# A change to a kernel

A Trainium2 kernel in raw Bass. Each change is traced through the code before it is run; then its result is given, and at the end why.

## The inputs

From the reference program:

~~~python
kernel_name = 'mk_xattn_seq_d2_seqx_r8_8b004c'
~~~

The reference program's inputs, by name, type and shape:

~~~text
x: float32 [4, 256, 160]
ctx_2048: float32 [4, 1601, 256]
fside_Bx4x4_0: float32 [4, 4, 4]
fside_S_0: float32 [256]
L0_xattn_w_q: float32 [160, 160]
L0_xattn_w_k: float32 [256, 160]
L0_xattn_w_v: float32 [256, 160]
L0_xattn_w_k_ip: float32 [256, 160]
L0_xattn_w_v_ip: float32 [256, 160]
L0_xattn_w_out: float32 [160, 160]
L0_xattn_b_out: float32 [160]
L1_xattn_W_q: float32 [160, 160]
L1_xattn_W_k: float32 [256, 160]
L1_xattn_W_v: float32 [256, 160]
L1_xattn_W_k_ip: float32 [256, 160]
L1_xattn_W_v_ip: float32 [256, 160]
L1_xattn_W_out: float32 [160, 160]
L1_xattn_b_out: float32 [160]
~~~

## The kernel

This version passes the check below. Parts that the changes do not touch are left out, as marked.

~~~python
from contextlib import ExitStack
import numpy as np
import concourse.bass as bass
from concourse import mybir
F32 = mybir.dt.float32
BF16 = mybir.dt.bfloat16
F16 = mybir.dt.float16
U32 = mybir.dt.uint32
ALU = mybir.AluOpType
ACT = mybir.ActivationFunctionType
AX = mybir.AxisListType
P = 128
B, S, D, C = 4, 256, 160, 256
H, DH = 20, 8
TOK = 1601
IP = (8, 4)
TXT = (TOK - IP[0], TOK - IP[1])
NT = (TOK + P - 1) // P
NPAD = NT * P
NK = 1600
PAIRS = H // 2
G = B * PAIRS
NH = S // P
U = B * NH
VW = (9, 13)
# ... lines 26 to 32 stand in the diff
EPS = 1e-12
NEG = -10000.0
SEM_SCALE = 0.5
SHIFT = (0.0, 14 * float(np.log(2.0)) / SCALE)
KSEG = ((0, 0, 128, 0, 0), (1, 0, 32, 0, 16), (1, 32, 96, 1, 0))
KREST = 2 * D - 2 * P
def build(nc, x, ctx_in, bbox, spatial, w, consts, out):
    top = ExitStack()
    with top:
# ... lines 42 to 48 stand in the diff
        ps_y = top.enter_context(nc.psum_tensor("ps_y", [P, 2, 512], F32))
        ps_t = top.enter_context(nc.psum_tensor("ps_t", [P, 2, 512], F32))
        ps_v = top.enter_context(nc.psum_tensor("ps_v", [P, 512], F32))
        ps_n = top.enter_context(nc.psum_tensor("ps_n", [P, 512], F32))
        banks = [ps_x[:, 0], ps_x[:, 1], ps_y[:, 0], ps_y[:, 1], ps_t[:, 0], ps_t[:, 1], ps_v[:, :], ps_n[:, :]]
        K = dict(
            ident=sbuf("ident", [P, P], F32), identb=sbuf("identb", [P, P], BF16), fold=sbuf("fold", [P, 2 * VW[0]], F32),
            xq=sbuf("xq", [P, U, D], F32),
            ipT=sbuf("ipT", [P, 2, B, IP[0]], F32),
            eh=sbuf("eh", [P, B, NT, XW], F16), el=sbuf("el", [P, B, NT, XW], F16),
            inv=sbuf("inv", [P, 3, B], F32),
# ... lines 60 to 66 stand in the diff
                n = IP[layer]
                L = dict(
                    parts=(sbuf(f"qp0_{layer}", [P, 3, U * P], BF16, st), sbuf(f"qp1_{layer}", [D - P, 3, U * P], BF16, st)),
                    kq_loaded=[st.enter_context(nc.semaphore(f"kq_loaded_{m}_{layer}")) for m in range(RING)],
                    sent=[st.enter_context(nc.semaphore(f"sent_{m}_{layer}")) for m in range(2)],
                    wo=(sbuf(f"wo0_{layer}", [P, D], F32, st), sbuf(f"wo1_{layer}", [D - P, D], F32, st)),
                    bv=tuple(sbuf(f"bv{i}_{layer}", [b - a, B, D], F32, st) for i, (a, b) in enumerate(token_rows(layer))),
# ... lines 74 to 79 left out
                if not layer:
# ... lines 81 to 83 left out
                    with ExitStack() as first:
                        e32 = sbuf("e32", [P, NT, C], F32, first)
                        ctx_loaded = first.enter_context(nc.semaphore("ctx_loaded"))
                        queries(nc, K, L, 0, banks, w, consts, KS[0], QS[0], (x, ctx_in, e32, ctx_loaded, bbox))
                        prepare(nc, K, L, banks, ctx_in, w, e32, ctx_loaded, KS, QS, VS)
                else:
                    queries(nc, K, L, 1, banks, w, consts, KS[1], QS[1], None, spatial)
                attend(nc, K, L, layer, KS[layer], QS[layer], VS, ps_x, ps_y, ps_t, ps_v, ps_n)
                close(nc, K, L, layer, banks, out if layer else None)
# ... lines 93 to 101 stand in the diff
    n = o % RING
    loaded = L["kq_loaded"][n]
# ... lines 104 to 116 stand in the diff
    with ExitStack() as st:
        def sbuf(name, shape, dt):
            return st.enter_context(nc.sbuf_tensor(name, shape, dt))
        def sem(name):
            return st.enter_context(nc.semaphore(name))
        LAST = TOK - P * (NT - 1)
        TR, KI, KC = (NT + 1) // 2, 10, 400
# ... lines 124 to 137 left out
        weights_in, init = sem("weights_in"), sem("init")
        pool_init = sem("pool_init")
        filled = [sem(f"filled_{n}") for n in range(8)]
        freed = [sem(f"freed_{n}") for n in range(8)]
        ip_done, k0_done, k1_done, k2_done = sem("ip_done"), sem("k0_done"), sem("k1_done"), sem("k2_done")
        k_sent = sem("k_sent")
        amax_done, amax_all, bits = sem("amax_done"), sem("amax_all"), sem("bits")
        vh_done = sem("vh_done")
        centred, exp_done, sm_step = sem("centred_0"), sem("exp_done_p"), sem("sm_step")
        smax = K["res"][:, RR * KC:RR * KC + U * H]
        ssum = K["n2"][:].rearrange("p g h -> p (g h)")[:, 0:U * H]
        eh_done, el_done = sem("eh_done"), sem("el_done")
# ... lines 150 to 152 left out
        with nc.Block() as block:
            @block.sync
            def _(sp):
                def load(b):
                    src = ctx_in[b] if isinstance(b, int) else ctx_in[bass.ds(b, 1)].rearrange("a t c -> (a t) c")
                    sp.dma_start(e32[:, 0:NT - 1, :], src[0:P * (NT - 1)].rearrange("(t p) c -> p t c", p=P)).then_inc(ctx_loaded, 16)
                    sp.dma_start(e32[0:LAST, NT - 1, :], src[P * (NT - 1):TOK]).then_inc(ctx_loaded, 16)
                def send(b):
                    if isinstance(b, int) and b == B - 1:
                        sp.wait_ge(k_sent, 16 * SENDS * (B - 1))
                        sp.wait_ge(pool_init, 6)
                        load_pair(sp, K, L, 0, KS[0], QS[0], 0, 0, first=True)
                    for m, r0, rows, l, h0 in KSEG:
                        sp.wait_ge(k2_done, KI * b + 4 * (m + 1))
                        sp.wait_ge(init, 1)
                        for part in range(3):
                            dst = KS[l][h0:h0 + rows // DH, bass.ds(b, 1), part]
                            sp.dma_start(dst, kp[r0:r0 + rows, m, part, :]).then_inc(k_sent, 16)
                    sp.wait_ge(k2_done, KI * (b + 1))
                    sp.wait_ge(init, 1)
                    for j in range(2):
                        for part in range(3):
                            dst = KS[1][H - KREST // DH:H, bass.ds(b, 1), part].rearrange("h b d (g j k) -> h b d g j k", j=2, k=KC)[:, :, :, :, j]
                            src = kp[KREST * j:KREST * (j + 1), 2, part, 0:2 * KC].rearrange("p (g k) -> p g k", k=KC)
# ... lines 177 to 200 left out
            def _(pe):
                def batch(b, first):
# ... lines 203 to 207 left out
                    for n in range(TR):
                        ps = bank(n)
# ... lines 210 to 215 left out
                    for n in range(KI):
# ... lines 217 to 221 left out
                        ps = bank(TR + n)
# ... lines 223 to 232 left out
                    for t in range(NT):
                        n = TR + KI + t
                        ps = bank(n)
# ... lines 236 to 242 left out
            def copy_transposed(eng, copy, b, n):
                nt = 2 if n < TR - 1 else 1
                eng.wait_ge(filled[n], fills(b, n))
                src = banks[n][:, 0:nt * 2 * P].rearrange("p (t c q) -> p c t q", t=nt, c=2)
                dst = ctxT[:, :, 2 * n * P:(2 * n + nt) * P].rearrange("p c (t q) -> p c t q", t=nt)
# ... lines 248 to 258 left out
            def _(act):
                def batch(b, first):
                    for n in range(TR) if first else (1, 3, 4, 5):
                        copy_transposed(act, nc.scalar.copy, b, n)
                    if first:
                        act.wait_ge(centred, 1)
                        nc.scalar.activation(L["sc"][:], L["sc"][:], ACT.Exp).then_inc(exp_done, 1)
                    if not first:
                        act.wait_ge(k_sent, 16 * SENDS * b)
                    for n in range(KI):
                        m, kc = n // 4, n % 4
                        act.wait_ge(filled[(TR + n) % 8], fills(b, TR + n))
                        nc.scalar.copy(kp[:, m, 0, kc * KC:(kc + 1) * KC], banks[(TR + n) % 8][:, 0:KC]).then_inc(k0_done, 1)
                        if n == 3:
                            act.wait_ge(bits, 6 * (b + 1))
                            scale = scales[:, 0:1].bitcast(F32)
                            act.wait_ge(init, 3)
                            for t0, t1, rows in ((0, NT - 1, P), (NT - 1, NT, TXT[1] - P * (NT - 1))):
                                nc.scalar.activation(context_part(K["eh"], rows, b, t0, t1), e32[0:rows, t0:t1, :], ACT.Copy,
                                                     scale=scale[0:rows]).then_inc(eh_done, 1)
                    act.wait_ge(pool_init, 4)
# ... lines 280 to 282 left out
                    for t in range(NT):
                        n = TR + KI + t
                        act.wait_ge(filled[n % 8], fills(b, n))
                        rows = min(P, TXT[0] - t * P)
                        nc.scalar.copy(vaug[0:rows, :, t, :, 0:DH], banks[n % 8][0:rows, 0:D].rearrange("p (g i d) -> p g i d", g=PAIRS, i=2))
                        rows = min(P, TXT[1] - t * P)
# ... lines 289 to 295 left out
            def _(pool):
                nc.gpsimd.memset(vaug[:], 0.0)
                nc.gpsimd.memset(vcut[:], 0.0).then_inc(pool_init, 1)
                pool.wait_ge(pool_init, 1)
                for l, ones in ((0, vaug[:, :, :, :, DH]), (1, vcut[:, :, 0, :, :, DH])):
                    rows = TXT[l] - P * (NT - 1)
                    nc.gpsimd.memset(ones[:, :, 0:NT - 1], 1.0)
                    last = nc.gpsimd.memset(ones[0:rows, :, NT - 1], 1.0)
                last.then_inc(pool_init, 3)
                pool.wait_ge(amax_done, 1)
                nc.gpsimd.partition_all_reduce(amax[:, 3:4], amax[:, 2:3], P, bass.bass_isa.ReduceOp.max).then_inc(amax_all, 1)
                def batch(b):
                    pool.wait_ge(amax_done, b + 2)
                    nc.gpsimd.partition_all_reduce(amax[:, 1:2], amax[:, 0:1], P, bass.bass_isa.ReduceOp.max).then_inc(amax_all, 1)
                def last_parts(b):
                    for n in range(KI):
                        m, kc = n // 4, n % 4
                        k1 = kp[:, m, 1, kc * KC:(kc + 1) * KC]
                        k2 = kp[:, m, 2, kc * KC:(kc + 1) * KC]
                        pool.wait_ge(k1_done, KI * b + n + 1)
                        nc.gpsimd.tensor_tensor(k2, rem[:, n % RR, :], k1, ALU.subtract).then_inc(k2_done, 1)
# ... lines 317 to 326 stand in the diff
                    last_parts(b)
            @block.vector
            def _(dve):
                nc.vector.memset(K["eh"][:, :, NT - 1, :], 0.0).then_inc(init, 2)
                nc.vector.memset(K["el"][:, :, NT - 1, :], 0.0).then_inc(init, 1)
                nc.vector.memset(expo[:, 0:1], 118.0)
                dve.wait_ge(weights_in, 64)
                nc.vector.tensor_reduce(amax[:, 2:3], wv[:, :, D:2 * D], AX.XY, ALU.max, apply_absolute_value=True).then_inc(amax_done, 1)
                dve.wait_ge(init, 3)
                nc.vector.tensor_copy(K["identb"][:], K["ident"][:]).then_inc(init, 1)
# ... lines 337 to 343 left out
                def batch(b, first):
# ... lines 345 to 351 left out
                    nc.vector.tensor_reduce(amax[:, 0:1], e32[:], AX.XY, ALU.max, apply_absolute_value=True).then_inc(amax_done, 1)
                    for n in range(KI):
                        m, kc = n // 4, n % 4
                        k0 = kp[:, m, 0, kc * KC:(kc + 1) * KC]
                        k1 = kp[:, m, 1, kc * KC:(kc + 1) * KC]
# ... lines 357 to 360 left out
                        nc.vector.tensor_tensor(r, banks[(TR + n) % 8][:, 0:KC], k0, ALU.subtract).then_inc(freed[(TR + n) % 8], 1)
                        dve.wait_ge(freed[(TR + n) % 8], fills(b, TR + n))
                        nc.vector.tensor_copy(k1, r).then_inc(k1_done, 1)
# ... lines 364 to 385 left out
                        if n in (5, 6):
                            t0, t1, rows = ((0, NT - 1, P), (NT - 1, NT, TXT[1] - P * (NT - 1)))[n - 5]
                            dve.wait_ge(eh_done, 2 * b + n - 4)
                            nc.vector.scalar_tensor_tensor(out=context_part(K["el"], rows, b, t0, t1), in0=e32[0:rows, t0:t1, :],
                                                           scalar=scales[0:rows, 0:1].bitcast(F32),
                                                           in1=context_part(K["eh"], rows, b, t0, t1), op0=ALU.mult, op1=ALU.subtract).then_inc(el_done, 1)
                    if first:
                        dve.wait_ge(exp_done, 1)
                        link(normalise(nc.vector, link, L, 0, None, ssum))
                    for t in range(NT):
                        n = TR + KI + t
                        rows = min(P, TXT[1] - t * P)
# ... lines 398 to 407 left out
def queries(nc, K, L, layer, banks, w, consts, KS, QS, first, spatial=None):
    with ExitStack() as st:
        def sbuf(name, shape, dt):
            return st.enter_context(nc.sbuf_tensor(f"{name}_{layer}", shape, dt))
        def sem(name):
            return st.enter_context(nc.semaphore(f"{name}_{layer}"))
# ... lines 414 to 416 left out
        CH = ((0, P), (P, D))
# ... lines 418 to 424 left out
        r = (sbuf("qr0", [P, U * P], F32), sbuf("qr1", [R1, U * P], F32))
        wki, wvi = sbuf("wki", [P, 2, D], F32), sbuf("wvi", [P, 2, D], F32)
        bias = sbuf("bias", [P, D], F32)
        mask_k = (sbuf("mask_k0", [P, W], F32), sbuf("mask_k1", [R1, W], F32))
        mask_v = tuple(sbuf(f"mask_v{i}", [b - a, D], F32) for i, (a, b) in enumerate(RC))
        ip_rep = sbuf("ip_rep", [P, 2, B, W], F32)
# ... lines 431 to 436 stand in the diff
        bv_made, bv_done, sc_made = sem("bv_made"), sem("bv_done"), sem("sc_made")
        if first:
            x, ctx_in, e32, ctx_loaded, bbox = first
            tokens = sbuf("tokens", [B * IP[0], C], F32)
            boxes = sbuf("boxes", [P, B, 4, 4], F32)
            grid = sbuf("grid", [P, 1 + NH], F32)
# ... lines 443 to 445 left out
            boxes_in, dve_step, zeroed = sem("boxes_in"), sem("mask_step"), sem("zeroed")
            first_in, ip_turned, ip_out = sem("first_in"), sem("ip_turned"), sem("ip_out")
        NLOAD = 7 + len(RC) + (NH + 1 if layer else 0)
        if layer:
            sq, ones = sbuf("sq", [P, 2, B, n], F32), sbuf("ones", [P, P], F32)
            sq_done, sq_made = sem("sq_done"), sem("sq_made")
        with nc.Block() as block:
            @block.sync
            def _(sp):
                def load(dst, src, signal=loaded):
                    sp.dma_start(dst, src).then_inc(signal, 16)
# ... lines 457 to 479 left out
                load(bias[:], w["bo"][layer].partition_broadcast(P))
                if first:
                    load(boxes[:].rearrange("p b m c -> p (b m c)"), bbox.rearrange("b m c -> (b m c)").partition_broadcast(P), boxes_in)
                    load(grid[:], consts["grid"], boxes_in)
                    load(K["fold"][:], consts["fold"], boxes_in)
                if layer:
# ... lines 486 to 496 stand in the diff
            @block.tensor
            def _(pe):
                if first:
                    pe.wait_ge(first_in, 16 * (3 + B))
# ... lines 501 to 513 left out
                for m, (c0, c1) in enumerate(CH):
                    for h in range(2):
                        ps = banks[4 + 2 * m + h][0:c1 - c0, :]
                        pe.matmul(ps, w0[:, c0:c1], xT0[:, h * 512:(h + 1) * 512], start=True, stop=False)
                        pe.matmul(ps, w1[:, c0:c1], xT1[:, h * 512:(h + 1) * 512], start=False, stop=True).then_inc(made, 1)
                pe.wait_ge(loaded, 16 * NLOAD)
# ... lines 520 to 547 left out
            def _(act):
                if first:
                    act.wait_ge(ip_turned, 1)
                    nc.scalar.copy(K["ipT"][:].rearrange("p c b n -> p (c b n)"), banks[7][:, 0:2 * B * IP[0]]).then_inc(ip_out, 1)
                act.wait_ge(turned, 1)
                for h in range(2):
                    nc.scalar.copy(xT0[:, h * 512:(h + 1) * 512], banks[h]).then_inc(xT_done, 1)
                for m in range(2):
                    for h in range(2):
                        act.wait_ge(made, 2 * m + h + 1)
                        nc.scalar.copy(qT[m][0:(P, R1)[m], h * 512:(h + 1) * 512], banks[4 + 2 * m + h][0:(P, R1)[m], :]).then_inc(q_done, 1)
                act.wait_ge(kip_made, 1)
                if layer:
                    act.wait_ge(sq_made, 1)
                    nc.scalar.copy(L["token_sq"][:].rearrange("p b n -> p (b n)"), banks[0][:, P:P + B * n])
                for i, (a, b) in enumerate(CH):
                    nc.scalar.copy(kip[i][:].rearrange("p b n -> p (b n)"), banks[i][0:b - a, 0:B * n]).then_inc(kip_out, 1)
                for u in range(U):
                    act.wait_ge(sc_made, u + 1)
# ... lines 567 to 572 stand in the diff
                for r0 in range(R1, P, R1):
                    nc.gpsimd.memset(qT[1][r0:r0 + R1, :], 0.0).then_inc(padded, 1)
                    nc.gpsimd.memset(bk[1][r0:r0 + R1].rearrange("p b h n -> p (b h n)"), 0.0).then_inc(padded, 1)
                pool.wait_ge(padded, 4 * (P // R1 - 1))
                pool.wait_ge(loaded, 16 * NLOAD)
                if first:
# ... lines 579 to 590 left out
            def _(dve):
# ... lines 592 to 607 left out
                dve.wait_ge(loaded, 16 * NLOAD)
                dve.wait_ge(kip_out, 2)
                for i in range(2):
                    rows = CH[i][1] - CH[i][0]
# ... lines 612 to 621 left out
                if first:
# ... lines 623 to 628 left out
                    for h in range(NH):
# ... lines 630 to 636 left out
                        link(vec.tensor_scalar(L["mask"][:, h:U:NH, 0, 0:4], covered[:].unsqueeze(2).to_broadcast([P, B, 4]), NEG, None, ALU.mult))
def attend(nc, K, L, layer, KS, QS, VSs, ps_x, ps_y, ps_t, ps_v, ps_n):
    with ExitStack() as st:
        def sbuf(name, shape, dt):
            return st.enter_context(nc.sbuf_tensor(f"{name}_{layer}", shape, dt))
        def sem(name):
# ... lines 643 to 649 stand in the diff
        pe32 = sbuf("pe32", [P, 2 - layer, NT, 2 * S], F32)
        if layer:
            ph = sbuf("ph", [P, 2, NT, 2 * S], F16)
            pl = sbuf("pl", [P, 2, NT, 2 * S], F16)
# ... lines 654 to 660 stand in the diff
        mp = sbuf("mp", [P, 2, 4, 2], BF16)
        ready = sem("ready")
        kq_loaded = L["kq_loaded"]
        v_loaded = [sem(f"v_loaded_{n}") for n in range(2)]
        chunk_made, chunk_max = sem("chunk_made"), sem("chunk_max")
        m1, m2, m3, m_parts = sem("m1"), sem("m2"), sem("m3"), sem("m_parts")
        m_turned, m_rows = sem("m_turned"), sem("m_rows")
        st_made, exp_done = sem("st_made"), sem("exp_done")
        if layer:
            half_done, low_done, norm_made, norm_out = sem("half_done"), sem("low_done"), sem("norm_made"), sem("norm_out")
# ... lines 671 to 685 stand in the diff
        def uses(k, o, n):
            return (4 // n) * k + o // n + 1
        def steps(eng, step):
            for s in range(-2, 2):
                step(0, s)
            with eng.Fori(0, (G - 4) // 4, 1) as k:
# ... lines 692 to 695 left out
        def has(k, o, d):
            return not isinstance(k, int) or 0 <= o + d < G
        with nc.Block() as block:
            @block.sync
            def _(sp):
# ... lines 701 to 707 stand in the diff
                    s = 4 * k + o
                    if not isinstance(s, int) or s >= 2:
                        sp.wait_ge(v_placed if layer else acc_made, s - 1)
                        sp.wait_ge(ready, 2)
                    src = VS[bass.ds(k + o // B, 1), o % B].rearrange("g p n -> (g p) n" if layer else "g p t n -> (g p) (t n)")
                    sp.dma_start(vb[:, o % 2].rearrange("p c t i n -> p (c t i n)"), src).then_inc(v_loaded[o % 2], 16)
# ... lines 714 to 716 left out
                sp.wait_ge(L["sent"][1], 16 * 6)
# ... lines 718 to 720 left out
                with sp.Fori(1, G // 4, 1) as k:
                    for o in range(4):
                        load_v(k, o - 3)
                        load(k, o)
                for s in range(G - 3, G):
                    load_v(0, s)
                if not layer:
                    sp.wait_ge(L["v1_sent"], 16 * B)
# ... lines 729 to 763 stand in the diff
                    if layer or not has(k, o, -2):
# ... lines 765 to 785 stand in the diff
                    s, n = 4 * k + o, (o - 1) % 2
# ... lines 787 to 793 stand in the diff
                            last = pe.matmul(ps_v[r0:r0 + cols, 0:S], vb[:, n, 0, t, i, :], pe32[:, n, t, i * S:(i + 1) * S],
                                             start=(t < 2), stop=(t >= NT - 2))
                    if tiles[-1] == NT - 1:
                        last.then_inc(acc_made, 1)
                def unit(k, o, q):
                    s, n = 4 * k + o, (o - 1) % 2
                    hh, t = q // NT, q % NT
                    if t == 0:
                        at_least(pe, norm_out, 4 * (s - 1) + hh - 1)
# ... lines 803 to 809 stand in the diff
                    ps = (ps_v, ps_n)[hh % 2][:, 0:cols + C]
                    pe.matmul(ps, hi, eh, start=(t == 0), stop=False)
                    pe.matmul(ps, hi, el, start=False, stop=False)
                    last = pe.matmul(ps, lo, eh, start=False, stop=(t == NT - 1))
# ... lines 814 to 832 stand in the diff
            def _(act):
                def step(k, o):
                    s = 4 * k + o
                    def unit_out(d, hh):
                        if not layer or not has(k, o, d):
                            return
                        act.wait_ge(norm_made, 4 * (s + d) + hh + 1)
                        g = 4 * (s + d) + hh
                        i, h = hh // NH, hh % NH
                        ps = (ps_v, ps_n)[hh % 2]
                        v0, c0 = ((0, cols), (C, 0))[i]
                        dst = K["n2"][:].rearrange("p g h -> p (g h)")
                        dst = dst[:, g:g + 1] if isinstance(g, int) else dst[:, bass.ds(g, 1)]
                        if not isinstance(g, int) or g >= 2:
                            act.wait_ge(norm_out, g - 1)
                        nc.scalar.activation(junk[:, hh % 2, :], ps[:, c0:c0 + C], ACT.Square, accum_out=dst)
                        dst = result_of(K, 1)[:, s + d, h, i, :] if isinstance(s, int) else \
                            result_of(K, 1)[:, bass.ds(s + d, 1), h, i, :].rearrange("p g v -> p (g v)")
                        nc.scalar.copy(dst, ps[:, v0:v0 + cols]).then_inc(norm_out, 1)
                    unit_out(-2, 3)
# ... lines 853 to 879 stand in the diff
                            src = ps_n[:, 0:32 * NH].rearrange("p (h n) -> p h n", h=NH)[:, :, 0:2 * cols]
                            nc.scalar.copy(dst, src).then_inc(turned_out, 1)
                steps(act, step)
            @block.gpsimd
            def _(pool):
                nc.gpsimd.memset(shift[:], SHIFT[layer]).then_inc(ready, 1)
                pool.wait_ge(ready, 2)
                def step(k, o):
# ... lines 888 to 891 left out
                    nc.gpsimd.tensor_tensor(mn[:, n], mm[:, n], shift[:], ALU.add).then_inc(m2, 1)
                    if not isinstance(s, int) or s >= 2:
                        pool.wait_ge(m_turned, s - 1)
                    nc.gpsimd.tensor_tensor(mp[:, n, :, 0], mm[:, n], shift[:], ALU.add).then_inc(m3, 1)
                    pool.wait_ge(m2, s + 1)
                    pool.wait_ge(m3, s + 1)
                    nc.gpsimd.tensor_tensor(mp[:, n, :, 1], mn[:, n], mp[:, n, :, 0], ALU.subtract).then_inc(m_parts, 1)
                steps(pool, step)
# ... lines 900 to 945 stand in the diff
    sc = L["sc"]
    if layer:
        link(vec.tensor_tensor(sc[:], sc[:], extra[:].rearrange("p u h n -> p u (h n)"), ALU.add))
    else:
        for u in range(U):
# ... lines 951 to 965 left out
def close(nc, K, L, layer, banks, out):
    with ExitStack() as st:
        def sbuf(name, shape, dt):
            return st.enter_context(nc.sbuf_tensor(f"{name}_{layer}", shape, dt))
        def sem(name):
            return st.enter_context(nc.semaphore(f"{name}_{layer}"))
        n = IP[layer]
        CH = ((0, P), (P, D))
# ... lines 974 to 978 left out
        both = sbuf("both", [P, U, D], F32)
        oT = (sbuf("oT0", [P, U, P], F32), sbuf("oT1", [D - P, U, P], F32))
        dve_step = sem("dve_step")
        pT_made, pT_out0, o_made, o_out = sem("pT_made"), sem("pT_out0"), sem("o_made"), sem("o_out")
        pT_out1 = sem("pT_out1") if len(RC) > 1 else None
        oT_made, oT_out0, oT_out1 = sem("oT_made"), sem("oT_out0"), sem("oT_out1")
        y_made, y_out = sem("y_made"), sem("y_out")
        if layer:
            stored, root_done = sem("stored"), sem("root_done")
            centred, exp_done, prob_done = sem("centred"), sem("exp_done"), sem("prob_done")
# ... lines 989 to 993 left out
        with nc.Block() as block:
            if layer:
                @block.sync
                def _(sp):
# ... lines 998 to 1001 left out
                    sp.wait_ge(stored, 16 * U)
# ... lines 1003 to 1141 left out
~~~

## The check

Each version is built for the chip and then run in the instruction-level simulator with its race detector on. The run must end, and the outputs must be finite and agree with the reference within bounds. A version can fail by a data race, a semaphore race, a deadlock, NaN or inf, wrong values, a read of memory that it has not written, or a refusal by the build. The simulator fills memory that was never written with NaN and refuses most reads of bytes that still belong to an earlier tile.

## Change 1, to the kernel above

~~~diff
--- before.py
+++ after.py
@@ -26,7 +26,9 @@
 AT = 14
 XW = AT + C + AT
 RING = 4
-KROWS = 96
+HALF = 64
+MROWS = 2
+KROWS = MROWS + 48
 Q_PART = (0, 0, 0, 1, 1, 2)
 K_RUNS = ((0, 3), (3, 2), (5, 1))
 SCALE = float(DH) ** -0.5
@@ -42,7 +44,7 @@
         def sbuf(name, shape, dt, stack=top):
             return stack.enter_context(nc.sbuf_tensor(name, shape, dt))
         KS = [nc.dram_tensor(f"k_parts_{l}", [H, B, 3, DH, NK], BF16).ap() for l in range(2)]
-        QS = [nc.dram_tensor(f"q_parts_{l}", [H, 6, DH, B, S], BF16).ap() for l in range(2)]
+        QS = [nc.dram_tensor(f"q_parts_{l}", [H, KROWS, B, S], BF16).ap() for l in range(2)]
         VS = [nc.dram_tensor("v_cols_0", [PAIRS, B, P, NT, 2 * VW[0]], F32).ap(),
               nc.dram_tensor("v_cols_1", [PAIRS, B, P, 2 * NT * 2 * VW[1]], F16).ap()]
         ps_x = top.enter_context(nc.psum_tensor("ps_x", [P, 2, 512], F32))
@@ -60,7 +62,7 @@
             res=sbuf("res", [P, G * NH * 2 * VW[1]], F32),
             n2=sbuf("n2", [P, G, 4], F32),
             kb=sbuf("kb", [P, RING, NPAD], BF16),
-            qb=sbuf("qb", [P, RING, 2 * S], BF16),
+            qb=sbuf("qb", [P, RING, S], BF16), no_max=sbuf("no_max", [MROWS * H, U * P], BF16),
         )
         for layer in range(2):
             with ExitStack() as st:
@@ -93,9 +95,19 @@
 def token_rows(layer):
     W = H * IP[layer]
     return ((0, min(P, W)),) + (((P, W),) if W > P else ())
-CHUNK_AT = ({0: (1, 3), 2: (1, 4), 3: (1, 5), 5: (1, 6), 7: (1, 7), 8: (2, 0), 10: (2, 1), 11: (2, 2)},
-            {0: (1, 1), 2: (1, 2), 3: (1, 3), 5: (1, 4), 6: (1, 5), 8: (1, 6), 9: (1, 7), 11: (2, 0)})
-PRODUCTS_AT = {1: (0, 1), 2: (2, 3), 4: (4, 5), 7: (6, 7), 9: (8, 9), 10: (10, 11), 12: (12,)}
+FILLS = 15
+EXP_AT = {0: 0, 2: 1, 4: 2, 6: 3, 8: 4, 10: 5, 12: 6}
+MAX_AT = {1: 0, 3: 1, 5: 2, 7: 3, 9: 4, 11: 5, 13: 6, 14: 7}
+GROUPS = ((0, 1), (2, 3), (4, 5), (6, 7), (8, 9), (12,), (10, 11))
+GROUP_OF = {t: k for k, tiles in enumerate(GROUPS) for t in tiles}
+TURN_AT = 5
+AHEAD = 3
+QUARTER = 400
+PRODUCTS_AFTER = {2: (0, 1), 4: (2, 3), 6: (4, 5), 8: (6, 7), 10: (8, 9), 12: (10, 11), 13: (12,)}
+UNITS_AFTER = {2: (0, 10), 5: (10, 21), 8: (21, 31), 11: (31, 42), 14: (42, 52)}
+UNIT_OUT_AFTER = {2: 0, 4: 1, 5: 2}
+def max_chunk(j):
+    return (1, 8 - AHEAD + j) if j < AHEAD else (2, j - AHEAD)
 def send_cut_v(sp, VS, L, b):
     sp.dma_start(VS[1][:, bass.ds(b, 1)].rearrange("g b p n -> p b g n"), L["vcut"][:].rearrange("p g c t i n -> p g (c t i n)")).then_inc(L["v1_sent"], 16)
 def load_pair(sp, K, L, layer, KS, QS, k, o, first=False):
@@ -104,13 +116,13 @@
     for i in range(2):
         for j, parts in K_RUNS:
             src = KS[bass.ds(2 * (k + o // B) + i, 1), o % B, 0:parts, :, 0:TXT[layer]].rearrange("h j d k -> (h j d) k")
-            r0 = 48 * i + DH * j
+            r0 = HALF * i + MROWS + DH * j
             sp.dma_start(K["kb"][r0:r0 + DH * parts, n, 0:TXT[layer]], src).then_inc(loaded, 16)
     if first:
-        sp.wait_ge(L["sent"][0], 16 * 6)
+        sp.wait_ge(L["sent"][0], 16 * 7)
     for i in range(2):
-        src = QS[bass.ds(2 * (k + o // B) + i, 1), :, :, o % B, :].rearrange("h j d q -> (h j d) q")
-        sp.dma_start(K["qb"][48 * i:48 * i + 48, n, i * S:(i + 1) * S], src).then_inc(loaded, 16)
+        src = QS[bass.ds(2 * (k + o // B) + i, 1), :, o % B, :].rearrange("h r q -> (h r) q")
+        sp.dma_start(K["qb"][HALF * i:HALF * i + KROWS, n, :], src).then_inc(loaded, 16)
 def result_of(K, layer):
     return K["res"][:, 0:G * NH * 2 * VW[layer]].rearrange("p (g h i v) -> p g h i v", g=G, h=NH, i=2)
 def prepare(nc, K, L, banks, ctx_in, w, e32, ctx_loaded, KS, QS, VS):
@@ -317,10 +329,10 @@
                 batch(0)
                 last_parts(0)
                 pool.wait_ge(amax_all, 2)
-                nc.gpsimd.memset(K["qb"][:], 0.0)
                 nc.gpsimd.memset(K["kb"][:, :, TXT[0]:NPAD], 0.0).then_inc(pool_init, 1)
                 pool.wait_ge(pool_init, 5)
-                nc.gpsimd.memset(K["kb"][KROWS:KROWS + 2, :, 0:TXT[0]], 1.0).then_inc(pool_init, 1)
+                nc.gpsimd.memset(K["kb"][0:MROWS, :, 0:TXT[0]], 1.0)
+                nc.gpsimd.memset(K["kb"][HALF:HALF + MROWS, :, 0:TXT[0]], 1.0).then_inc(pool_init, 1)
                 pool.wait_ge(pool_init, 6)
                 for b in range(1, B):
                     batch(b)
@@ -431,6 +443,7 @@
         kip = (sbuf("kip0", [P, B, n], F32), sbuf("kip1", [R1, B, n], F32))
         bk = (sbuf("bk0", [P, B, H, n], F32), sbuf("bk1", [P, B, H, n], F32))
         w_in, loaded, padded = sem("w_in"), sem("loaded"), sem("padded")
+        no_max, blank = K["no_max"], sem("blank")
         turned, xT_done, made, q_done = sem("turned"), sem("xT_done"), sem("made"), sem("q_done")
         cut = (sem("cut_0"), sem("cut_1"))
         rep_done, kip_made, kip_out, bk_done = sem("rep_done"), sem("kip_made"), sem("kip_out"), sem("bk_done")
@@ -486,11 +499,15 @@
                     for h in range(NH):
                         load(L["spat"][:, h:h + 1], spatial[h * P:(h + 1) * P].rearrange("(p o) -> p o", o=1))
                     load(ones[:], consts["ones"])
+                if first:
+                    sp.wait_ge(blank, 1)
+                load(QS[:, 0:MROWS].rearrange("h r b q -> h r (b q)"), no_max[:], L["sent"][0])
                 for m in range(2):
                     sp.wait_ge(cut[m], 4)
                     h0, nh = ((0, P // DH), (P // DH, R1 // DH))[m]
                     for j, part in enumerate(Q_PART):
-                        dst = QS[h0:h0 + nh, j].rearrange("h d b q -> h d (b q)")
+                        r0 = MROWS + DH * j
+                        dst = QS[h0:h0 + nh, r0:r0 + DH].rearrange("h d b q -> h d (b q)")
                         load(dst, parts[m][:, part, :], L["sent"][m])
                     if layer and m == 0:
                         load_pair(sp, K, L, layer, KS, QS, 0, 0, first=True)
@@ -567,6 +584,9 @@
                     nc.scalar.activation(L["sc"][:, u], banks[u][:, 0:W], ACT.Copy, scale=SCALE)
             @block.gpsimd
             def _(pool):
+                if first:
+                    nc.gpsimd.memset(no_max[:], 0.0).then_inc(blank, 1)
+                    pool.wait_ge(blank, 1)
                 for r0 in range(R1, P, R1):
                     nc.gpsimd.memset(xT1[r0:r0 + R1, :], 0.0).then_inc(padded, 1)
                     nc.gpsimd.memset(w1[r0:r0 + R1, :], 0.0).then_inc(padded, 1)
@@ -643,7 +663,7 @@
             return st.enter_context(nc.semaphore(f"{name}_{layer}"))
         VS = VSs[layer]
         NV = TXT[layer]
-        CUT = ((NV + 1) // 2, NV // 2)
+        NE = len(GROUPS)
         kb, qb = K["kb"], K["qb"]
         cols = VW[layer]
         vb = sbuf("vb", [P, 2, 1 + layer, NT, 2, cols], F16 if layer else F32)
@@ -654,7 +674,7 @@
             junk = sbuf("junk", [P, 2, S], F32)
         else:
             acc = sbuf("acc", [P, 2, S], F32)
-        mx = sbuf("mx", [P, 2, 8], F32)
+        mx = sbuf("mx", [P, 2, 8, 2], F32)
         mm = sbuf("mm", [P, 2, 4], F32)
         mn = sbuf("mn", [P, 2, 4], F32)
         shift = sbuf("shift", [P, 4], F32)
@@ -671,15 +691,10 @@
             v_placed = sem("v_placed")
         else:
             acc_made, acc_out, turned, turned_out = sem("acc_made"), sem("acc_out"), sem("turned"), sem("turned_out")
-        HALVES = (NT + 1) // 2
-        USES = NT + layer
-        MAX_AT = NT - 2 + layer
-        def TURN(o, pos):
-            return (o * USES + pos) % 2
-        def tile_bank(o, t):
-            return ps_t[:, TURN(o, USES - 1 if t == NT - 1 else t), :]
-        def maxima_bank(o):
-            return ps_t[KROWS:KROWS + 2, TURN(o, NT - 1), :] if layer else ps_n[KROWS:KROWS + 2, :]
+        def scores_bank(p):
+            return (ps_x, ps_y, ps_t)[p % 3]
+        def maxima_bank(i):
+            return scores_bank(10)[HALF * i:HALF * i + MROWS, 0, S:2 * S]
         def at_least(eng, semaphore, value):
             if not isinstance(value, int) or value > 0:
                 eng.wait_ge(semaphore, value)
@@ -701,7 +716,7 @@
                 sp.wait_ge(ready, 2)
                 def load(k, o):
                     s = 4 * k + o
-                    sp.wait_ge(st_made, NT * (s - RING + 1))
+                    sp.wait_ge(st_made, NE * (s - RING + 1))
                     sp.wait_ge(ready, 2)
                     load_pair(sp, K, L, layer, KS, QS, k, o)
                 def load_v(k, o):
@@ -729,35 +744,45 @@
             @block.tensor
             def _(pe):
                 pe.wait_ge(ready, 2)
-                def scores(k, o, c):
-                    if not has(k, o, 1):
+                def freed_by_exp(k, o, p):
+                    s = 4 * k + o + (p - 3) // FILLS
+                    at_least(pe, exp_done, NE * s + EXP_AT[(p - 3) % FILLS] + 1)
+                def freed_by_max(k, o, p):
+                    s = 4 * k + o + (p - 3) // FILLS
+                    made = 8 * (s + 2) - AHEAD + MAX_AT[(p - 3) % FILLS] + 1
+                    at_least(pe, chunk_max, min(made, 8 * G) if isinstance(s, int) else made)
+                def scores(k, o, p):
+                    d, c = max_chunk(MAX_AT[p])
+                    if not has(k, o, d):
                         return
-                    s, n = 4 * k + o + 1, (o + 1) % RING
-                    hh, e = c // 2, c % 2
+                    s, n = 4 * k + o + d, (o + d) % RING
+                    h, e = c // 4, c % 4
                     if c == 0:
-                        pe.wait_ge(kq_loaded[n], 128 * uses(k, o + 1, RING))
-                    at_least(pe, chunk_max, 8 * s + c - 1)
-                    ps = (ps_x, ps_y)[c % 2]
-                    k0, k1 = (0, CUT[0]) if e == 0 else (CUT[0], NV)
-                    for a in range(k0, k1, 512):
-                        z = min(a + 512, k1)
-                        last = pe.matmul(ps[:, (a - k0) // 512, 0:z - a], qb[0:KROWS, n, hh * P:(hh + 1) * P],
-                                         kb[0:KROWS, n, a:z], start=True, stop=True)
+                        pe.wait_ge(kq_loaded[n], 128 * uses(k, o + d, RING))
+                    if (p - 3) % FILLS in MAX_AT:
+                        freed_by_max(k, o, p)
+                    else:
+                        freed_by_exp(k, o, p)
+                    if not has(k, o, 0):
+                        at_least(pe, chunk_max, 8 * s + c - 1)
+                    if p == 13 and has(k, o, 1):
+                        pe.wait_ge(m_rows, 4 * k + o + 2)
+                    a, z = e * QUARTER, min((e + 1) * QUARTER, NV)
+                    for i in range(2):
+                        rows = slice(HALF * i, HALF * i + KROWS)
+                        last = pe.matmul(scores_bank(p)[:, i, 0:z - a], qb[rows, n, h * P:(h + 1) * P], kb[rows, n, a:z], start=True, stop=True)
                     last.then_inc(chunk_made, 1)
                 def turn_max(k, o):
                     if not has(k, o, 1):
                         return
                     s = 4 * k + o
                     pe.wait_ge(m_parts, s + 2)
-                    if layer:
-                        if has(k, o, 0):
-                            pe.wait_ge(exp_done, NT * s + NT - 2)
-                    elif has(k, o, -2):
-                        pe.wait_ge(turned_out, s - 1)
-                    else:
-                        at_least(pe, m_rows, s + 1)
+                    freed_by_max(k, o, 10)
+                    if not has(k, o, 2):
+                        at_least(pe, exp_done, NE * s + EXP_AT[4] + 1)
                     for hh in range(4):
-                        last = pe.matmul(maxima_bank(o)[:, hh * P:(hh + 1) * P], mp[:, (o + 1) % 2, hh, :], K["identb"][:],
+                        i, h = hh // NH, hh % NH
+                        last = pe.matmul(maxima_bank(i)[:, h * P:(h + 1) * P], mp[:, (o + 1) % 2, hh, :], K["identb"][:],
                                          start=True, stop=True)
                     last.then_inc(m_turned, 1)
                 def turn_result(k, o):
@@ -765,21 +790,31 @@
                         return
                     s = 4 * k + o
                     pe.wait_ge(acc_out, s - 1)
-                    pe.wait_ge(m_rows, min(s + 1, G) if isinstance(s, int) else s + 1)
+                    at_least(pe, turned_out, s - 2)
                     for h in range(NH):
                         last = pe.matmul(ps_n[:, 32 * h:32 * h + 2 * cols], acc[:, o % 2, h * P:(h + 1) * P], K["fold"][:],
                                          start=True, stop=True)
                     last.then_inc(turned, 1)
-                def exponents(k, o, t):
+                def exponents(k, o, p):
                     if not has(k, o, 0):
                         return
                     s, n = 4 * k + o, o % RING
-                    if t == 0:
+                    if p == 0:
                         pe.wait_ge(m_rows, s + 1)
-                    if t or not layer:
-                        at_least(pe, exp_done, NT * s + t - (0 if t == NT - 1 and layer else 1))
-                    pe.matmul(tile_bank(o, t), kb[0:KROWS + 2, n, t * P:(t + 1) * P], qb[0:KROWS + 2, n, :],
-                              start=True, stop=True).then_inc(st_made, 1)
+                        if isinstance(s, int) and s == 0:
+                            pe.wait_ge(chunk_max, 8 * 2 - AHEAD - 8 + MAX_AT[9] + 1)
+                    if (p - 3) % FILLS in EXP_AT:
+                        freed_by_exp(k, o, p)
+                    else:
+                        freed_by_max(k, o, p)
+                        if not has(k, o, 2):
+                            at_least(pe, exp_done, NE * s + EXP_AT[p] - 2)
+                    for a, t in enumerate(GROUPS[EXP_AT[p]]):
+                        for i in range(2):
+                            rows = slice(HALF * i, HALF * i + KROWS)
+                            last = pe.matmul(scores_bank(p)[:, i, a * S:(a + 1) * S], kb[rows, n, t * P:(t + 1) * P], qb[rows, n, :],
+                                             start=True, stop=True)
+                    last.then_inc(st_made, 1)
                 def products(k, o, tiles):
                     if layer or not has(k, o, -1):
                         return
@@ -787,7 +822,7 @@
                     if tiles[0] == 0:
                         at_least(pe, acc_out, s - 1)
                         pe.wait_ge(v_loaded[n], 16 * uses(k, o - 1, 2))
-                    pe.wait_ge(exp_done, NT * (s - 1) + tiles[-1] + 1)
+                        pe.wait_ge(exp_done, NE * s)
                     for i in range(2):
                         for t in tiles:
                             r0 = 32 * (2 * i + t % 2)
@@ -803,7 +838,7 @@
                     if hh == 0:
                         if t == 0:
                             pe.wait_ge(v_placed, s)
-                        pe.wait_ge(low_done, HALVES * (s - 1) + t // 2 + 1)
+                        pe.wait_ge(low_done, NE * (s - 1) + GROUP_OF[t] + 1)
                     b, c0 = (o - 1) % B, (1, AT)[hh // NH]
                     hi, lo = ph[:, n, t, hh * P:(hh + 1) * P], pl[:, n, t, hh * P:(hh + 1) * P]
                     eh, el = K["eh"][:, b, t, c0:c0 + cols + C], K["el"][:, b, t, c0:c0 + cols + C]
@@ -814,19 +849,19 @@
                     if t == NT - 1:
                         last.then_inc(norm_made, 1)
                 def step(k, o):
-                    for t in range(NT):
-                        if t == MAX_AT:
+                    for p in range(FILLS):
+                        if p == 9:
                             turn_max(k, o)
-                        exponents(k, o, t)
-                        if t in CHUNK_AT[layer]:
-                            d, c = CHUNK_AT[layer][t]
-                            scores(k, o + d - 1, c)
-                        if t == 6:
+                        if p in EXP_AT:
+                            exponents(k, o, p)
+                        else:
+                            scores(k, o, p)
+                        if p == 6:
                             turn_result(k, o)
-                        if t in PRODUCTS_AT:
-                            products(k, o, PRODUCTS_AT[t])
-                        if layer and has(k, o, -1):
-                            for q in range(4 * t, 4 * t + 4):
+                        if p in PRODUCTS_AFTER:
+                            products(k, o, PRODUCTS_AFTER[p])
+                        if layer and p in UNITS_AFTER and has(k, o, -1):
+                            for q in range(*UNITS_AFTER[p]):
                                 unit(k, o, q)
                 steps(pe, step)
             @block.scalar
@@ -853,27 +888,33 @@
                     if has(k, o, -2) and not layer:
                         act.wait_ge(acc_made, s - 1)
                         nc.scalar.copy(acc[:, o % 2, :], ps_v[:, 0:S]).then_inc(acc_out, 1)
-                    for t in range(NT):
-                        if t in (4, 7, 10):
-                            unit_out(-1, t // 3 - 1)
-                        if t == MAX_AT and has(k, o, 1):
+                    for p, e in EXP_AT.items():
+                        if e == TURN_AT and has(k, o, 1):
                             act.wait_ge(m_turned, s + 2)
-                            nc.scalar.copy(qb[KROWS:KROWS + 2, (o + 1) % RING, :], maxima_bank(o)).then_inc(m_rows, 1)
+                            if has(k, o, 0):
+                                act.wait_ge(st_made, NE * s + e + 1)
+                            for i in range(2):
+                                last = nc.scalar.copy(qb[HALF * i:HALF * i + MROWS, (o + 1) % RING, :], maxima_bank(i))
+                            last.then_inc(m_rows, 1)
                         if has(k, o, 0):
-                            if t == 0 and (not isinstance(s, int) or s >= 2):
+                            if e == 0 and (not isinstance(s, int) or s >= 2):
                                 if not layer:
                                     act.wait_ge(acc_made, s - 1)
                                 else:
                                     act.wait_ge(norm_made, 4 * (s - 1))
-                            act.wait_ge(st_made, NT * s + t + 1)
-                            if layer and t % 2 == 0 and (not isinstance(s, int) or s >= 1):
-                                act.wait_ge(low_done, HALVES * (s - 1) + t // 2 + 1)
-                            nc.scalar.activation(pe32[:, 0 if layer else o % 2, t, :], tile_bank(o, t), ACT.Exp, scale=SCALE).then_inc(exp_done, 1)
-                            if layer and (t % 2 == 1 or t == NT - 1):
-                                t0 = t - t % 2
-                                act.wait_ge(exp_done, NT * s + t + 1)
-                                nc.scalar.copy(ph[:, o % 2, t0:t + 1, :], pe32[:, 0, t0:t + 1, :]).then_inc(half_done, 1)
-                        if t == 6 and not layer and has(k, o, -2):
+                            act.wait_ge(st_made, NE * s + e + 1)
+                            if layer and (not isinstance(s, int) or s >= 1):
+                                act.wait_ge(low_done, NE * (s - 1) + e + 1)
+                            t0, w = GROUPS[e][0], len(GROUPS[e])
+                            dst = pe32[:, 0 if layer else o % 2, t0:t0 + w, :].rearrange("p t (i q) -> p t i q", i=2)
+                            src = scores_bank(p)[:, :, 0:w * S].rearrange("p i (t q) -> p t i q", t=w)
+                            nc.scalar.activation(dst, src, ACT.Exp, scale=SCALE).then_inc(exp_done, 1)
+                            if layer:
+                                act.wait_ge(exp_done, NE * s + e + 1)
+                                nc.scalar.copy(ph[:, o % 2, t0:t0 + w, :], pe32[:, 0, t0:t0 + w, :]).then_inc(half_done, 1)
+                        if e in UNIT_OUT_AFTER:
+                            unit_out(-1, UNIT_OUT_AFTER[e])
+                        if e == 3 and not layer and has(k, o, -2):
                             act.wait_ge(turned, s - 1)
                             dst = result_of(K, 0).rearrange("p g h i v -> p g h (i v)")
                             dst = dst[:, s - 2] if isinstance(s, int) else dst[:, bass.ds(s - 2, 1)].rearrange("p g h n -> p (g h) n")
@@ -900,46 +941,48 @@
             @block.vector
             def _(dve):
                 if layer:
-                    nc.vector.memset(kb[KROWS:KROWS + 2, :, TXT[0]:NV], 1.0)
+                    for i in range(2):
+                        nc.vector.memset(kb[HALF * i:HALF * i + MROWS, :, TXT[0]:NV], 1.0)
                 nc.vector.memset(ps_v[:], 0.0).then_inc(ready, 1)
                 def step(k, o):
                     s = 4 * k + o
-                    def chunk(d, c):
+                    def chunk(p):
+                        d, c = max_chunk(MAX_AT[p])
                         if not has(k, o, d):
                             return
                         pair = s + d
                         if c == 0 and (not isinstance(s, int) or pair >= 2):
                             dve.wait_ge(m1, pair - 1)
                         dve.wait_ge(chunk_made, 8 * pair + c + 1)
-                        w = CUT[c % 2]
-                        src = (ps_x, ps_y)[c % 2][:].rearrange("p a b -> p (a b)")[:, 0:w]
-                        nc.vector.tensor_reduce(mx[:, (o + d) % 2, c:c + 1], src, AX.X, ALU.max).then_inc(chunk_max, 1)
+                        w = min(QUARTER, NV - QUARTER * (c % 4))
+                        nc.vector.tensor_reduce(mx[:, (o + d) % 2, c, :], scores_bank(p)[:, :, 0:w], AX.X, ALU.max).then_inc(chunk_max, 1)
                         if c == 7:
                             dve.wait_ge(chunk_max, 8 * (pair + 1))
                             if not isinstance(s, int) or pair >= 1:
                                 dve.wait_ge(m3, pair)
-                            nc.vector.tensor_reduce(mm[:, (o + d) % 2], mx[:, (o + d) % 2].rearrange("p (h e) -> p h e", e=2),
+                            nc.vector.tensor_reduce(mm[:, (o + d) % 2].rearrange("p (i h) -> p i h", i=2),
+                                                    mx[:, (o + d) % 2].rearrange("p (h e) i -> p i h e", h=NH),
                                                     AX.X, ALU.max, negate=True).then_inc(m1, 1)
-                    def low(n):
+                    def low(e):
                         if not layer or not has(k, o, 0):
                             return
-                        t0, t1 = 2 * n, min(2 * n + 2, NT)
-                        dve.wait_ge(half_done, HALVES * s + n + 1)
+                        t0, t1 = GROUPS[e][0], GROUPS[e][-1] + 1
+                        dve.wait_ge(half_done, NE * s + e + 1)
                         nc.vector.tensor_tensor(pl[:, o % 2, t0:t1, :], pe32[:, 0, t0:t1, :], ph[:, o % 2, t0:t1, :],
                                                 ALU.subtract).then_inc(low_done, 1)
-                    for t in range(NT):
-                        if t == 4 and layer and has(k, o, 0):
+                    for p in range(FILLS):
+                        if p == 6 and layer and has(k, o, 0):
                             dve.wait_ge(v_loaded[o % 2], 16 * uses(k, o, 2))
                             at_least(dve, norm_made, 4 * (s - 1))
                             for c, part in enumerate((K["eh"], K["el"])):
                                 for i, c0 in enumerate((1, AT + C)):
                                     last = nc.vector.tensor_copy(part[:, o % B, :, c0:c0 + cols], vb[:, o % 2, c, :, i, :])
                             last.then_inc(v_placed, 1)
-                        if t in CHUNK_AT[layer]:
-                            chunk(*CHUNK_AT[layer][t])
-                        if t % 2 == 0 and t:
-                            low(t // 2 - 1)
-                    low(HALVES - 1)
+                        if p in MAX_AT:
+                            chunk(p)
+                        elif p:
+                            low(EXP_AT[p] - 1)
+                    low(NE - 1)
                 steps(dve, step)
 def centre(vec, link, L, layer, extra, smax):
     n = IP[layer]
~~~

### Trace

1. Hunks in order.
 - Constants: `HALF = 64`, `MROWS = 2`, `KROWS = 50`.
 - `QS` becomes [20, 50, 4, 256]; `qb` shrinks to [P, RING, 256]; `no_max` [40, 1024] is new.
 - Schedule tables: 15 fills per step, 7 exponent groups, 8 max chunks of 400 keys.
 - `load_pair`: rows 64i+2.., `sent[0]` waited at 16*7.
 - `prepare`: the `qb` memset goes; ones go to `kb` rows 0:2 and 64:66.
 - `queries`: semaphore `blank`, a Pool memset, one DMA into `QS[:, 0:2]`, part rows shifted by 2.
 - `attend`: `mx` [P,2,8,2]; `ps_x`, `ps_y`, `ps_t` form a ring of three bank pairs; maxima move into `ps_y[:,0]`, columns 256:512; the exponent group counts on PE, ACT, DVE and SP use NE = 7.

2. Who fills `qb` now that `memset(K["qb"][:], 0.0)` is gone? Each `load_pair` writes `K["qb"][HALF * i:HALF * i + KROWS, n, :]`, rows 0:50 and 64:114, exactly the rows that `rows = slice(HALF * i, HALF * i + KROWS)` reads. In DRAM, rows 0:2 come from `no_max` and rows 2:50 from r0 = 2+8j, j = 0..5, ending at 50. The zero source is [40,1024] and its target [20,2,1024], equal counts; the part DMAs already pair [16,8,1024] with 128 rows. Pool's memset raises `blank`, and SP waits for 1. Layer 1 reuses the bytes.

3. Does the count follow? `sent[0]` receives 1+6 DMAs, 112 = 16*7. A pair has six K runs and two Q loads, 128, matching `128 * uses(...)`.

4. `kb` rows. Runs j = 0, 3, 5 fill rows 2:26, 26:42 and 42:50 of each half, up to TXT. Columns 1593:1664 are zeroed on all partitions. Rows 0:2 and 64:66 hold ones to 1593; layer 1 adds 1593:1597 before DVE raises `ready`. Rows 50:64 are never read. During scores the Q maxima rows are zero, so the ones contribute nothing.

5. Operand legality. K = 50 from partitions 0 and 64 fits two 64-row tiles. Could they write one bank together, which the Trainium skill's PSUM page says can collide? Head i=0 always writes `[:, 0, ...]` and i=1 always `[:, 1, ...]`, in scores and exponents alike. Widths are at most 400 and 512 columns. Maxima start at partitions 0 and 64 and use the full contraction. DVE reads [P,2,w] into [P,2]; the last widths are 393 or 397.

6. Bank ring: 15 is divisible by 3, so fill p reuses fill p-3 across steps. Middle trip s = 10:
 - p=0 follows fill 12 of step 9: `exp_done` 7*9+7 = 70.
 - p=2 follows fill 14 of step 9, pair 11 chunk 4: 8*11-3+7+1 = 93 = 88+5.
 - p=7 follows exponent fill 4: 73. p=10 follows chunk fill 7, pair 12 chunk 0: 97.
 - p=13 follows exponent fill 10: 76, and `m_rows` 12.
 Each value is the one its consumer sets.

7. First trips. Step -2 issues pair 0 chunks 0..4 at p=7,9,11,13,14. Chunk 3 reuses `ps_y` from chunk 0; `8*s+c-1` is 2 and suffices. Chunk 4 reuses `ps_t` from chunk 2; value 3 suffices. Step -1: p=1 needs chunk 3, count 4, supplied. p=3 waits 5, p=5 waits 6, p=7 waits 7, and p=9 waits 8, all covering the previous bank user. p=13 waits for `m_rows` 1. Step 0, p=0 sits in `ps_x`, last used by fill 9, pair 1 chunk 1, count 10; the special wait is 16-3-8+4+1 = 10.

8. Last trips, G = 40. At s=38, fills 7, 9, 11, 13 and 14 are absent. p=10 really follows fill 4, needing 7s+3; the fallback is 7s+5-2. p=12 follows fill 6, needing 7s+4, and gets it. At s=39, p=2 follows fill 8 of step 38, needing 7s-2, and waits 7s-1; p=4 follows fill 10, needing 7s-1, and waits 7s; p=6 waits 7s+1 and p=8 waits 7s+2, both exact. The clamp to 8*G is reachable, because pair 39 finishes chunk 7 at step 38.

9. Can maxima collide with fill 10 in `ps_y[:,0]`? Before `turn_max`, PE waits for chunk 7's reader, or for `exp_done` of fill 4 when that chunk is absent. ACT waits for both `m_turned` and `st_made` NE*s+6, so fill 10 has landed when it reads. Group 5 is `(12,)`, width 256, so it leaves columns 256:512 intact; `start=True` clears bits, not data. The next writer, p=13, waits for `m_rows`. At s=38 p=13 is absent, and p=4 of step 39 waits for all exponents of step 38, the last two of which are issued on ACT after the copy.

10. Does the zero load of `qb` rows 0:2 race the maxima copy? The copy follows scores, chunk maxima, Pool and `m_turned`, which all follow the load. Reuse for pair s waits `NE * (s - RING + 1)`, the last exponent read of pair s-4. Closed.

11. Index order: chunk c is h*4+e; `"p (h e) i -> p i h e"` reduces to (i h), which `i, h = hh // NH, hh % NH` decodes. The Exp source and destination are both p,t,i,q. Group (10,11) lands in tiles 10:12 and (12,) in tile 12.

12. Layer 0 products begin after `exp_done` NE*s, all of pair s-1, so later tiles need no wait. Each of 13 tiles occurs once. `ps_n` no longer holds maxima; `turned_out` s-2 protects the preceding result, and ACT reads after group 3. `pe32` is reused only after `acc_made` s-1.

13. Layer 1 deadlock question. Unit hh 0 ends at q=12, inside p=5's range; ACT asks for it after e=2, and PE reaches p=5 with only e=1 needed. hh 1 ends at q=25, in p=8, asked after e=4. The maxima copy at e=5 comes before `unit_out(-1, 2)`, whose q=38 is in p=11; hh 3's first unit q=39 needs only the hh 1 output. PE p=13 then has its `m_rows`. DVE's low(5) at p=12 needs ACT's e=5, already free to run. No cycle.

14. `low_done` uses `GROUP_OF`: t=10 waits group 6, t=12 group 5, both completed by DVE. `pe32` reuse waits for the same group's low in the previous pair. `ph` reuse waits for `norm_made` 4*(s-1), and `pl` follows via `half_done`. `v_placed` s holds before pair s-1 is multiplied.

15. SP look-ahead: pair s+2 is first read in step s; its load needs `st_made` 7*(s-1), complete in step s-2. Space: `no_max` adds 2048 B and `qb` gives back 2048 B; `mx` adds 64 B. Growth is small.

16. The riskiest access is maxima sharing `ps_y[:,0]` with fill 10. It is closed by ACT's `st_made` wait and by `pe.wait_ge(m_rows, 4 * k + o + 2)`. Tail fallbacks match actual last users. No fault was found; the forecast is a pass, with residual risk in unprinted lines.

Verdict before the run: it passes the check (chance of passing: 84 in 100).

### Result

The version passed the check. It also gave the right result on a Trainium2 chip.

## Why change 1 passed

A near version failed with a data race:

~~~text
PsumBankConflict: PSUM bank conflict (core 0): Activation READ(ps_y) and the earlier PE WRITE(ps_y) both use PSUM bank 2, partitions 0-31, and nothing orders them: the earlier instruction is PE instruction #431 and engine Activation is only synchronized with PE instructions through #428.
Prior Instruction I-1875 :  PE Matmult wait:S[chunk_max_0]>=17 out=[dt.float32@ps_y_set:[[1024, 128], [1, 256]]] in=[dt.bfloat16@qb_set:[[1024, 50], [1, 256]], dt.bfloat16@kb_set+1536:[[6656, 50], [1, 128]]] start_tensor_calc=True stop_tensor_calc=True tile_size=(64, 128) tile_position=(0, 0) 
[cut]
~~~

From that version to this one:

~~~diff
--- before.py
+++ after.py
@@ -779,4 +779,6 @@
                     pe.wait_ge(m_parts, s + 2)
                     freed_by_max(k, o, 10)
+                    if not has(k, o, 2):
+                        at_least(pe, exp_done, NE * s + EXP_AT[4] + 1)
                     for hh in range(4):
                         i, h = hh // NH, hh % NH
@@ -890,4 +892,6 @@
                         if e == TURN_AT and has(k, o, 1):
                             act.wait_ge(m_turned, s + 2)
+                            if has(k, o, 0):
+                                act.wait_ge(st_made, NE * s + e + 1)
                             for i in range(2):
                                 last = nc.scalar.copy(qb[HALF * i:HALF * i + MROWS, (o + 1) % RING, :], maxima_bank(i))
~~~

The tightest place is PSUM bank 2, `ps_y[:, 0]`. `turn_max` runs at `p == 9` and puts the maxima in its columns 256:512. PE then issues the two matmuls of fill 9 into `ps_x`, and after them fill 10, which is group `(12,)`; its i = 0 matmul writes columns 0:256 of the same bank as the maxima.

The columns are disjoint, so fill 10 does not overwrite the maxima. However, the PSUM skill page counts a collision per bank × quadrant, whatever the columns, and the message applies the same rule. `act.wait_ge(m_turned, s + 2)` orders ACT only behind the maxima matmuls. `act.wait_ge(st_made, NE * s + e + 1)`, with e = 5, puts the copy behind fill 10. PE's next `ps_y` write, fill 13, waits for `m_rows`.

The near version lacks that ACT wait. It also lacks the `exp_done` wait in `turn_max`, but `if not has(k, o, 2)` makes that wait apply only at the tail, where fill 7 is absent and fill 4 is the last user of the bank; it has no part in this message. The message fits s = 0: the PE write waits `chunk_max` ≥ 17 = 8\*2-3+3+1, reads `kb` at 1536 = 12\*128 and writes 256 columns. ACT was synchronized only through PE #428, while the write is #431. With two fill-9 matmuls between, #428 is likely the last maxima matmul. The message does not print the ACT instruction; it is likely the copy from `maxima_bank(0)`.

The trace in hindsight. The forecast was right, and step 9 decided it: it asked about this very bank sharing and closed it with the `st_made` wait that the near version lacks.

One false detail in step 9: "PE waits for chunk 7's reader". The wait `freed_by_max(k, o, 10)` is for fill 7, which holds chunk 0 of pair s+2: 8\*(s+2)+1, or 17 at s = 0.

The counts in steps 6, 7 and 8 recompute correctly: 70, 93, 73, 97 and 76; 10 for the first step; 7s+3 at s = 38. The 128 and 112 of step 3 and the space sum of step 15 hold as well.

The pass settles the deadlock doubt of step 13 for the simulated run. The separate chip result shows a right output there.

To carry over. When two producers' results share a PSUM bank and quadrant in disjoint columns, check that the reader of the first also waits for the later matmul into that bank, or that this matmul waits for the reader, and that the next writer waits for the reader. Disjoint columns do not prevent a conflict in the same bank and quadrant.
